# A change to a kernel

A Trainium2 kernel in raw Bass. Each change is traced through the code before it is run; then its result is given, and at the end why.

## The inputs

From the reference program:

~~~python
kernel_name = 'mk_metaformer_d4_conv_nhwc384_r4_c60a18'
~~~

The reference program's inputs, by name, type and shape:

~~~text
x: float32 [16, 16, 16, 96]
L0_conv_Wqkv: float32 [96, 288]
L0_conv_bqkv: float32 [288]
L0_conv_Wm: float32 [96, 96]
L0_conv_bm: float32 [96]
L0_conv_rel_table: float32 [49, 3]
L0_ffn_W1: float32 [384, 96]
L0_ffn_b1: float32 [384]
L0_ffn_W2: float32 [96, 384]
L0_ffn_b2: float32 [96]
L1_conv_w_qkv: float32 [96, 288]
L1_conv_w_out: float32 [96, 96]
L1_conv_b_out: float32 [96]
L1_ffn_gate_w: float32 [96, 4]
L1_ffn_gate_b: float32 [4]
L1_ffn_w1: float32 [4, 96, 384]
L1_ffn_b1: float32 [4, 384]
L1_ffn_w2: float32 [4, 384, 96]
L1_ffn_b2: float32 [4, 96]
L2_conv_w_pw1: float32 [96, 192]
L2_conv_star_scale: float32 [1]
L2_conv_star_bias: float32 [1]
L2_conv_w1: float32 [2, 8, 24, 24]
L2_conv_b1: float32 [2, 8, 24]
L2_conv_w2: float32 [2, 8, 24, 24]
L2_conv_b2: float32 [2, 8, 24]
L2_conv_w_pw2: float32 [192, 96]
L2_ffn_gate_w: float32 [96, 4]
L2_ffn_gate_b: float32 [4]
L2_ffn_w1: float32 [4, 96, 384]
L2_ffn_b1: float32 [4, 384]
L2_ffn_w2: float32 [4, 384, 96]
L2_ffn_b2: float32 [4, 96]
L3_conv_pwconv1_w: float32 [96, 192]
L3_conv_act1_scale: float32 [1]
L3_conv_act1_bias: float32 [1]
L3_conv_fc1_w: float32 [96, 24]
L3_conv_mlp_scale: float32 [1]
L3_conv_mlp_bias: float32 [1]
L3_conv_fc2_w: float32 [24, 768]
L3_conv_complex_weights: float32 [14, 8, 4, 2]
L3_conv_pwconv2_w: float32 [192, 96]
L3_ffn_gate_w: float32 [96, 4]
L3_ffn_gate_b: float32 [4]
L3_ffn_w1: float32 [4, 96, 384]
L3_ffn_b1: float32 [4, 384]
L3_ffn_w2: float32 [4, 384, 96]
L3_ffn_b2: float32 [4, 96]
~~~

## The kernel

This version passes the check below. Parts that the changes do not touch are left out, as marked.

~~~python
import numpy as np
import concourse.bass as bass
from concourse import mybir
from contextlib import ExitStack
F32 = mybir.dt.float32
F32R = mybir.dt.float32r
ALU = mybir.AluOpType
ACT = mybir.ActivationFunctionType
AX = mybir.AxisListType
P = 128
IMGS, HW, C = 16, 16, 96
TOK = IMGS * HW * HW
TILES = TOK // P
GT = 4
GROUPS = TILES // GT
GTOK = GT * P
HEADS, DH = 3, 32
QSCALE = DH ** -0.5
HID, EXP = 384, 4
# ... lines 20 to 36 left out
def program(nc, a, out):
    ctx = ExitStack()
    with ctx:
        def sb(name, shape, dt=F32):
            return ctx.enter_context(nc.sbuf_tensor(name, shape, dt))
        def sem(name):
            return ctx.enter_context(nc.semaphore(name))
        PS = ctx.enter_context(nc.psum_tensor("PS", [P, 8, 512], F32))
        def bank(i, n=512, rows=P):
            return PS[0:rows, i, 0:n]
        TB = bank(7, 512, C)
        GP = PS[:, 4, EXP * C:EXP * C + GT * 2 * EXP]
# ... lines 49 to 59 left out
        euler = sb("euler", [P, GT * EXP])
        XN = sb("XN", [P, GT, C])
        XH = [sb(f"XH{i}", [P, GTOK], F32R) for i in range(2)]
# ... lines 63 to 70 stand in the diff
        bm1 = sb("bm1", [P, 32])
        qT = sb("qT", [P, GTOK])
        V = sb("V", [P, GT, C])
        SC = sb("SC", [P, GT * HEADS * 64])
        mx = sb("mx", [P, HEADS * GT])
        PF = sb("PF", [P, HEADS, GT, P])
        PT = sb("PT", [P, HEADS, GTOK])
        sm = sb("sm", [P, HEADS * GT])
        rc = sb("rc", [P, HEADS * GT])
        OT = sb("OT", [C + 1, GTOK])
# ... lines 81 to 102 left out
        Y2 = sb("Y2", [P, FT, C])
        M1h = [sb(f"M1h{i}", [P, EXP * HID], F32R) for i in range(3)]
        M1l = [sb(f"M1l{i}", [P, EXP * HID], F32R) for i in range(3)]
# ... lines 106 to 111 stand in the diff
        GW = [sb(f"GW{i}", [P, 2 * EXP], F32R) for i in range(3)]
        gs = sb("gs", [P, GT, 2 * EXP])
        B2 = [sb(f"B2_{i}", [P, EXP, C]) for i in range(3)]
        GB = PF[:].rearrange("p h t j -> p (h t j)")[:, 0:GT * EXP * C].rearrange("p (t e c) -> p t e c", t=GT, e=EXP)
        H = [sb(f"H{i}", [P, CK, GTOK]) for i in range(2)]
# ... lines 117 to 136 left out
        BL, BK, BR = 8, 24, 32
# ... lines 138 to 140 left out
        hflat = [H[i][:, :, :].rearrange("p a b -> p (a b)") for i in range(2)]
        WID = (2 * P, MED)
        R, HH = ([hflat[0][:, o:o + GT * w].rearrange("p (t m) -> p t m", t=GT) for w in WID] for o in (0, 1024))
        XP = [hflat[0][:, o:o + 1152].rearrange("p (c i r n) -> p c i r n", c=2, i=2, r=2) for o in (2048, 3200)]
        O1 = hflat[0][:, 4352:4352 + 1152].rearrange("p (q n) -> p q n", q=4)
        Z = hflat[1][:, 4608:4608 + 1152].rearrange("p (c i r n) -> p c i r n", c=2, i=2, r=2)
        CL = hflat[1][:, 0:1152].rearrange("p (c n) -> p c n", c=2)
        ZX = hflat[1][:, 1152:2304].rearrange("p (c n) -> p c n", c=2)
        XF = [hflat[0][0:C, o:o + 1024].rearrange("p (c r i f) -> p c r i f", c=2, r=2, i=2) for o in (2048, 3200)]
        HA = hflat[0][:, 4352:4352 + GT * MED].rearrange("p (t m) -> p t m", t=GT)
        OF = [hflat[1][:, o:o + 1024].rearrange("p (c i n) -> p c i n", c=2, i=2) for o in (2304, 3840)]
        PF3 = hflat[1][:, 3456:3456 + 384].rearrange("p (i n) -> p i n", i=2)
        OU = hflat[1][:, 2304:2304 + 1152].rearrange("p (c i r n) -> p c i r n", c=2, i=2, r=2)
        PA = [hflat[1][:, o:o + GT * HEADS * 32] for o in (3072, 3456)]
        kT = hflat[0][:, 4608:4608 + HEADS * GTOK].rearrange("p (h t) -> p h t", h=HEADS)
        Y1 = [hflat[1][:, o:o + CH * FT * P].rearrange("p (c n) -> p c n", c=CH) for o in (0, CH * FT * P)]
        FX = hflat[1][:, 2 * CH * FT * P:2 * CH * FT * P + FT * C].rearrange("p (t c) -> p t c", t=FT)
# ... lines 158 to 164 stand in the diff
        YH = [hflat[0][:, o:o + CH * FT * P].rearrange("p (c n) -> p c n", c=CH) for o in (0, CH * FT * P)]
        cwx = sb("cwx", [112, 2 * NF])
        RB = sb("RB", [112, 3, 2 * HF])
# ... lines 168 to 181 left out
        RTm = sb("RTm", [C, 2, 4, NF])
        RT = [sb(f"RT{i}", [P, 4, C], F32R) for i in range(2)]
        MA = hflat[1][0:C, 0:1024].rearrange("p (q r n) -> p q r n", q=4, r=2)
# ... lines 185 to 191 stand in the diff
        xu = [sem(f"x_updated{i}") for i in range(8)]
        q_pe, k_pe, q_a, k_a, v_a, s_pe, sc_r, sc_a, mx_v, sub_v, exp_a = (
            sem(n) for n in ("q_pe", "k_pe", "q_a", "k_a", "v_a", "s_pe", "sc_r", "sc_a", "mx_v", "sub_v", "exp_a"))
        ptp_pe, pt_a, pt_v, tr_v, pv_pe, sum_v, rcp_v, nrm_v, ot_a, wo_pe = (
            sem(n) for n in ("ptp_pe", "pt_a", "pt_v", "tr_v", "pv_pe", "sum_v", "rcp_v", "nrm_v", "ot_a", "wo_pe"))
        ft_pe, fh_a, fl_v, fu_pe, y1_a, ab_v, gm1_v, gm2_v, g1_pe, g2_pe = (
            sem(n) for n in ("ft_pe", "fh_a", "fl_v", "fu_pe", "y1_a", "ab_v", "gm1_v", "gm2_v", "g1_pe", "g2_pe"))
        qs1_v, qs2_v, zero_p, y2_a = (sem(n) for n in ("qs1_v", "qs2_v", "zero_p", "y2_a"))
        fst_v, fag_p, fxn_p = (sem(n) for n in ("fst_v", "fag_p", "fxn_p"))
        cl_v, ge_a, fd_pe, y2_v = (sem(n) for n in ("cl_v", "ge_a", "fd_pe", "y2_v"))
        up_pe, gelu_a, dn_pe, gate_v, gexp_p, comb_v = (
            sem(n) for n in ("up_pe", "gelu_a", "dn_pe", "gate_v", "gexp_p", "comb_v"))
        part_v, row_d = sem("part_v"), sem("row_d")
        low_d = [sem(f"low_d{i}") for i in range(2)]
        h_pe, r_a, sq_a, h_v, dft_pe, xf_a, m1_pe, o1_a, m2_pe, z_a = (
            sem(n) for n in ("h_pe", "r_a", "sq_a", "h_v", "dft_pe", "xf_a", "m1_pe", "o1_a", "m2_pe", "z_a"))
        c_v, zx_p, o_v, fold_v, pp_pe, ps_a, id_pe = (sem(n) for n in ("c_v", "zx_p", "o_v", "fold_v", "pp_pe", "ps_a", "id_pe"))
        cw_pe, cw_a, w_pe, prod_v, y_p, pool_v, f1_pe, rt_a, rt_v, f2_pe, rt_pe, rt_x, le_a = (
            sem(n) for n in ("cw_pe", "cw_a", "w_pe", "prod_v", "y_p", "pool_v", "f1_pe", "rt_a", "rt_v", "f2_pe",
                             "rt_pe", "rt_x", "le_a"))
        cw_v, rt_h, sq2_a = sem("cw_v"), sem("rt_h"), sem("sq2_a")
        dc_a = sem("dc_a")
        stored, rt_m, gb_p, pad_v = (sem(n) for n in ("stored", "rt_m", "gb_p", "pad_v"))
# ... lines 215 to 236 left out
        def has(g, n, least=0, most=GROUPS - 1):
            return not isinstance(g, int) or least <= g + n <= most
        HALF = (slice(0, P // 2), slice(P // 2, P))
        def after(eng, s, value):
            if not (isinstance(value, int) and value <= 0):
                eng.wait_ge(s, value)
# ... lines 243 to 273 left out
        def _(sp):
            with nc.allow_non_contiguous_dma(reason="small weights"):
# ... lines 276 to 299 left out
                def stack(e, g):
                    p = g % 2
                    sp.wait_ge(lo_v, 8 * (2 + 2 * e) + g + 1)
                    for j in range(3):
                        if j > 0:
                            sp.dma_start(XS[p][j][0:C].bitcast(F32), XH[p][0:C, :].bitcast(F32)).then_inc(low_d[p], 16)
                        sp.dma_start(XS[p][j][C:P].bitcast(F32), XL[p][j * 32:j * 32 + 32, :].bitcast(F32)).then_inc(low_d[p], 16)
                expert_rows(0)
                for _ in range(1):
# ... lines 309 to 337 left out
                    for k in range(2):
                        for r in range(2):
                            for h in range(2):
                                rows = slice(64 * h + BR * k, 64 * h + BR * k + BK)
# ... lines 342 to 347 left out
                    for k in range(2):
                        for r in range(2):
                            for o in range(2):
                                rows, cols = (slice(64 * x + BR * k, 64 * x + BR * k + BK) for x in (r, o))
# ... lines 352 to 376 left out
            for g in range(GROUPS):
                sp.wait_ge(xu[7], g + 1)
# ... lines 379 to 382 left out
        def _(pool):
# ... lines 384 to 388 left out
            def normalise(m, eps, n, have, part, x, xn, turned, done):
                def rows(v):
# ... lines 391 to 403 left out
                pool.tensor_tensor(xn, x, rows(mean), ALU.subtract).then_inc(part, 1)
# ... lines 405 to 409 left out
                pool.tensor_tensor(xn, xn, rows(rs), ALU.mult).then_inc(done, 1)
# ... lines 411 to 418 left out
            def moe(phase, k, e):
                def body(g, p):
# ... lines 421 to 436 left out
                    if has(g, 0):
# ... lines 438 to 440 left out
                        pool.tensor_tensor(x, x, GB[:, :, 0, :], ALU.add).then_inc(xu[phase], 1)
# ... lines 442 to 485 left out
            mixer_walk(pool, mixer3, -1)
            moe(7, 6, 2)
        @block.scalar
# ... lines 489 to 500 stand in the diff
                act.dma_start(WM[1][C:C + 1, :], a["L1_conv_b_out"].rearrange("(a n) -> a n", a=1)).then_inc(watt, 16)
            def prep_hi(m, p, ups=None):
                act.wait_ge(tp_pe, m + 1)
                if ups is None:
                    after(act, xt_used, m - 1)
# ... lines 506 to 511 stand in the diff
                   .then_inc(fh_a, 1)
            def attention(phase, ka):
                bs = 32 if ka == 0 else 64
                def body(g, p):
# ... lines 516 to 521 stand in the diff
                            act.wait_ge(ptp_pe, 2 * g + u + 1)
                            act.activation(PTC[:, u * 6 * bs:(u + 1) * 6 * bs], bank(u, 6 * bs), ACT.Copy).then_inc(pt_a, 1)
# ... lines 524 to 529 stand in the diff
                        if ka == 1:
                            act.activation(OT[0:C, :].rearrange("c (r w q) -> c w r q", w=2, q=8),
                                           PS[0:C, 0:2, 0:GTOK // 2].rearrange("c w (r q) -> c w r q", q=8), ACT.Copy).then_inc(ot_a, 1)
# ... lines 533 to 554 stand in the diff
                        act.wait_ge(xt_used, m + 2)
                        act.activation(V[:].rearrange("p t c -> p (t c)"), bank(VW, GT * C), ACT.Copy).then_inc(v_a, 1)
                    if has(g, 3, 2, PREPS[phase]):
                        prep_hi(m + 3, 1 - p)
                attention_walk(act, body, ka)
            act.wait_ge(bias_v, 2)
            act.wait_ge(ms_v, 1)
            for h in range(HEADS):
                ins = act.activation(kT[C:P, h, :].rearrange("p (r j) -> p r j", j=32),
# ... lines 564 to 569 stand in the diff
                    c, u = j // 2, j % 2
                    act.wait_ge(fu_pe, 6 * q + j + 1)
                    after(act, ge_a, 3 * (q - 1))
                    act.activation(Y1[q % 2][:, c, u * 3 * P:(u + 1) * 3 * P], bank(j % 3, 3 * P), ACT.Identity,
                                   bias=b1c[:, c:c + 1]).then_inc(y1_a, 1)
            def ffn_out(q):
                act.wait_ge(fd_pe, 2 * q + 2)
                after(act, xu[1], q)
                act.activation(Y2[:].rearrange("p (u t) c -> p u (t c)", u=2), PS[:, 3:5, 0:3 * C], ACT.Copy).then_inc(y2_a, 1)
            ffn_y1(0)
            ffn_hi(1)
            for q in range(FG):
                if q + 1 < FG:
                    ffn_y1(q + 1)
                if q + 2 < FG:
# ... lines 585 to 590 stand in the diff
                    act.wait_ge(cl_v, 3 * q + c + 1)
                    after(act, fd_pe, 2 * (q - 1))
                    act.activation(YH[q % 2][:, c, :], Y1[q % 2][:, c, :], ACT.Gelu, scale=qs[:, 0:1]).then_inc(ge_a, 1)
            act.wait_ge(q_pe, 9)
            act.activation(qT[0:C, :], bank(0, 512, C), ACT.Copy, scale=QSCALE).then_inc(q_a, 1)
            act.wait_ge(k_pe, 9)
            act.activation(KT[0:C, :], bank(1, 512, C), ACT.Copy).then_inc(k_a, 1)
# ... lines 598 to 600 left out
            def moe(phase, k, e):
# ... lines 602 to 606 left out
                def body(g, p):
# ... lines 608 to 617 left out
                    if closing(g, phase) and phase == 5:
# ... lines 619 to 624 left out
                        mix_image(-1, 1, 0)
# ... lines 626 to 629 left out
            def mix_relu(kc, k, g):
# ... lines 631 to 634 left out
                for i in range(2):
                    if i == 1:
                        act.wait_ge(xt_used, 8 * k + g + 2)
                    ts = slice(2 * i, 2 * i + 2)
                    act.activation(R[kc][:, ts, :], bank(h_bank(kc, g, i), 2 * WID[kc]).rearrange("p (t m) -> p t m", t=2), ACT.Relu)\
                       .then_inc(r_a, 1)
            def mix_star(g, i):
                ts = slice(2 * i, 2 * i + 2)
                act.wait_ge(r_a, 2 * (8 + g + 1) + i + 1)
                act.activation(R[1][:, ts, :], R[1][:, ts, :], ACT.Square).then_inc(sq_a, 1)
# ... lines 645 to 648 left out
            def mix_square(g):
                for i in range(2):
                    ts = slice(2 * i, 2 * i + 2)
                    act.wait_ge(r_a, 2 * (g + 1) + i + 1)
                    act.activation(R[0][:, ts, :], R[0][:, ts, :], ACT.Square).then_inc(sq2_a, 1)
            def mix_spectrum(g, p):
                for n, j in enumerate(BY_IMAGE):
# ... lines 656 to 658 left out
                    act.activation(XP[1 - p][:, c, i, :, :], bank(dft_bank(g, j), 2 * FR).rearrange("p (r n) -> p r n", r=2), ACT.Copy,
                                   scale=SBc[0][:, 0:1]).then_inc(dc_a, 1)
# ... lines 661 to 663 left out
            def mix_image(g, p, i):
                act.wait_ge(dft_pe, 4 * (8 + g + 1) + 2 * i + 2)
                after(act, prod_v, 8 * g)
                act.activation(XF[1 - p][:, :, :, i, :], bank(dft3_bank(g, i), 512, C).rearrange("p (c r f) -> p c r f", c=2, r=2), ACT.Copy)\
                   .then_inc(xf_a, 2)
            def mix_out(kc, g):
# ... lines 670 to 672 left out
                act.activation(PF3, PS[:, PBK, 0:4 * C].rearrange("p (i n) -> p i n", i=2), ACT.Copy).then_inc(ps_a, 2)
# ... lines 674 to 695 left out
            def routing_relu(i, n=2):
                w = n // 2
                act.wait_ge(f1_pe, i + w)
                act.activation(hr[:, 0:n], TB[0:24, 0:n], ACT.Relu, scale=1.0 / (HW * HW)).then_inc(rt_a, w)
# ... lines 700 to 705 left out
            def routing_hi(i, p):
                act.wait_ge(rt_pe, i + 1)
                after(act, w_pe, 4 * (i - 1))
                for row in (0, 64):
                    ins = act.activation(RT[p][row:row + NF, :, :].rearrange("p q c -> p (q c)"),
                                         bank(route_bank(i), 4 * C, NF), ACT.Copy)
                ins.then_inc(rt_h, 1)
            def complex_weights():
                for j in range(4):
                    act.wait_ge(cw_pe, j + 1)
                    act.activation(CW[:, 2 * j * HF:2 * (j + 1) * HF], bank(CWB[j], 2 * HF, NF), ACT.Copy,
                                   scale=-1.0 if j == 3 else 1.0).then_inc(cw_a, 1)
# ... lines 718 to 720 left out
            def mixer3(g, p):
# ... lines 722 to 728 left out
                if has(g, -1):
                    mix_out(1, g - 1)
                if has(g, 1):
# ... lines 732 to 742 stand in the diff
        @block.vector
        def _(dve):
            for i in range(3):
                dve.memset(GBr[i][:, EXP:], 0.0)
# ... lines 747 to 752 stand in the diff
            dve.memset(onesf[:], 1.0).then_inc(ms_v, 1)
            def halves(hi, lo, src, count):
                dve.tensor_copy(hi, src).then_inc(split_v, 1)
                dve.wait_ge(split_v, count + 1)
                dve.tensor_tensor(lo, src, hi.bitcast(F32), ALU.subtract).then_inc(split_v, 1)
            def prep_stats(m, n, prev, this):
                if isinstance(n, int) and n >= GROUPS:
                    dve.wait_ge(this, n - GROUPS + 1)
                    n = n - GROUPS
                elif isinstance(prev, tuple):
# ... lines 763 to 765 left out
                after(dve, xn_p, m)
                for t in range(GT):
                    ins = dve.bn_stats(stats[:, t, :], xt(n, t))
# ... lines 769 to 774 stand in the diff
                    dve.tensor_reduce(pl[:, p, :], TB.rearrange("p (i n) -> p i n", i=2), AX.X, ALU.add).then_inc(pool_v, 1)
            def x6(q):
                return X[:, q * FT * C:(q + 1) * FT * C].rearrange("p (t c) -> p t c", t=FT)
# ... lines 778 to 782 left out
            def ffn_lo(q):
                dve.wait_ge(fh_a, q + 1)
                dve.tensor_tensor(FL[0:C, :].rearrange("p (u n) -> p u n", u=2), PS[0:C, FT_BANKS[min(q, 1)], 0:3 * P],
# ... lines 786 to 790 left out
            def attention(phase, ka, prev):
                bs = 32 if ka == 0 else 64
                scv = SC[:, 0:GT * HEADS * bs].rearrange("p (u j) -> p u j", j=bs)
                if ka == 0:
                    scu = SC[:, 0:GT * HEADS * bs].rearrange("p (a v j) -> p a v j", a=2, j=bs)
                    S = scores(0).rearrange("p u t h j -> p u (t h) j")
                    top = mx[:].rearrange("p (u v) -> p u v", u=2)
                else:
                    scu = SC[:, 0:GT * HEADS * bs].rearrange("p (t h j) -> p t h j", t=GT, j=bs)
                    S = scores(1)
                    top = mx[:].rearrange("p (t h) -> p t h", t=GT)
                upd = xu[phase]
                def body(g, p):
# ... lines 804 to 808 left out
                    if has(g, 1):
                        dve.wait_ge(s_pe, n + 2)
# ... lines 811 to 816 left out
                        dve.tensor_tensor(scu, S, top.unsqueeze(3).to_broadcast(list(S.shape)), ALU.subtract).then_inc(sub_v, 1)
# ... lines 818 to 820 left out
                    if has(g, 1):
# ... lines 822 to 826 left out
                        if ka == 1:
                            after(dve, ptp_pe, 2 * g + 2)
                            dve.tensor_tensor(PFC.rearrange("p (u j) -> p u j", j=bs), scv,
                                              rc[:].unsqueeze(2).to_broadcast([P, HEADS * GT, bs]), ALU.mult).then_inc(nrm_v, 1)
                        else:
# ... lines 832 to 835 left out
                            dve.transpose(PA[1 - p], SC[:, 0:GT * HEADS * bs]).then_inc(tr_v, 1)
                    if ka == 0 and isinstance(g, int):
# ... lines 838 to 841 left out
                        if g == 5:
                            weight_signs()
                            dve.wait_ge(xn_p, 8)
                            dve.wait_ge(xu[0], 2)
# ... lines 846 to 853 left out
                    if ka == 1 and isinstance(g, int) and g == GROUPS:
# ... lines 855 to 857 left out
            prep_stats(0, 0, (x_zero, 16), None)
            dve.wait_ge(w_bias, 48)
            for k in range(2):
                cols = slice(16 * k, 16 * k + 16)
                ins = dve.tensor_tensor(BI[C:P, :, cols], BI[C:P, :, cols], bm0[C:P, cols].unsqueeze(1).to_broadcast([P - C, HEADS, 16]), ALU.mult)
            ins.then_inc(bias_v, 1)
            dve.wait_ge(bias_v, 1)
            dve.tensor_tensor(BI[C:P], BI[C:P], bm1[C:P].unsqueeze(1).to_broadcast([P - C, HEADS, 32]), ALU.add).then_inc(bias_v, 1)
            dve.wait_ge(w_id, 16)
# ... lines 867 to 877 stand in the diff
            dve.tensor_copy(w1t[:], bank(1, HID, C)).then_inc(wt_v, 1)
            dve.wait_ge(wt_pe, 2)
            dve.tensor_copy(w2t[:], bank(2, CH * C).rearrange("p (c o) -> p c o", c=CH)).then_inc(wt_v, 1)
# ... lines 881 to 887 left out
            def weight_means():
                dve.wait_ge(wt_pe, 3)
                dve.tensor_scalar(gmean[:, 0:FG], bank(3, FG), 1.0 / (gs1 * C), None, ALU.mult)
                dve.tensor_scalar(gmean[:, 8:8 + FG], PS[:, 3, 16:16 + FG], 1.0 / (gs2 * HID), None, ALU.mult).then_inc(wt_v, 1)
            def weight_below():
                dve.wait_ge(wt_v, 5)
                for g in range(FG):
                    c1, c2 = slice(g * gs1, (g + 1) * gs1), slice(g * gs2, (g + 1) * gs2)
# ... lines 896 to 898 left out
            def weight_signs():
                dve.wait_ge(wt_v, 6)
                for g in range(FG):
                    c1, c2 = slice(g * gs1, (g + 1) * gs1), slice(g * gs2, (g + 1) * gs2)
# ... lines 903 to 906 left out
            def expert_weights(i):
# ... lines 908 to 910 left out
                halves(M1h[i][0:C], M1l[i][0:C], raw[0:C], EW[i])
# ... lines 912 to 933 left out
            def second_row(r):
                dve.wait_ge(g2_pe, 2 * r + 1)
                dve.tensor_reduce(gmx[:, 1:2], PS[0:1, 7, 256:256 + P], AX.X, ALU.max).then_inc(gm2_v, 1)
            def second_scale(r):
                dve.wait_ge(g2_pe, 2 * r + 2)
                dve.tensor_scalar(qe[:, 1:2], PS[:, 7, 384:385], QEPS, 1.0 / QB, ALU.add, ALU.mult).then_inc(qs2_v, 1)
# ... lines 940 to 945 left out
                dve.scalar_tensor_tensor(x6(r), Y2[:], qs[:, 1:2], x6(r), ALU.mult, ALU.add).then_inc(xu[1], 1)
            ffn_stats(2)
            for q in range(FG):
# ... lines 949 to 967 left out
                dve.tensor_reduce(gmx[:, 0:1], PS[0:1, 7, 0:P], AX.X, ALU.max).then_inc(gm1_v, 1)
# ... lines 969 to 976 left out
                dve.tensor_scalar(qe[:, 0:1], PS[:, 7, P:P + 1], QEPS, 1.0 / QB, ALU.add, ALU.mult).then_inc(qs1_v, 1)
# ... lines 978 to 991 left out
            def gating_head(b, m, b_layer):
                dve.wait_ge(xt_used, m + 1)
# ... lines 994 to 1088 left out
            def mix_x(kc, g, upd):
                dve.wait_ge(id_pe, 8 * kc + g + 1)
                dve.tensor_tensor(xg(g), xg(g), bank(IB[kc], GT * C), ALU.add).then_inc(upd, 1)
# ... lines 1092 to 1158 left out
            def mixer3(g, p):
# ... lines 1160 to 1173 left out
                if has(g, 3, 2, PREPS[6]):
                    prep_stats(m + 3, g + 3, xu[5], xu[6])
# ... lines 1176 to 1181 left out
                if prep:
                    prep_lo(m + 2, p, g + 2 if has(g, 2, 2) else None)
                if has(g, 0):
# ... lines 1185 to 1196 stand in the diff
            moe(7, 6, 2)
        @block.tensor
        def _(pe):
            def three(o, wh, wl, xh, xl):
# ... lines 1201 to 1213 stand in the diff
                if extra:
                    after(pe, *extra)
                for t in range(GT):
                    o = turned(m)[:, t * P:(t + 1) * P]
                    if windows:
                        o = o.rearrange("p (h r c) -> p r h c", h=2, r=8)
                    ins = pe.transpose(o, XN[:, t, :], ident[:])
                ins.then_inc(tp_pe, 1)
            def weight_turns():
                pe.wait_ge(wffn, 16 * 4)
                for c in range(CH):
                    ins = pe.transpose(PS[0:C, 1, c * P:(c + 1) * P], w1raw[:, c, :], ident[:])
                ins.then_inc(wt_pe, 1)
                for c in range(CH):
                    ins = pe.transpose(PS[:, 2, c * C:(c + 1) * C], w2raw[:, c * P:(c + 1) * P], ident[0:C, 0:C])
                ins.then_inc(wt_pe, 1)
            def weight_sums():
                pe.wait_ge(wt_v, 3)
                pe.matmul(PS[:, 3, 0:FG], onesf[0:C, :], gsum[0:C, 0:FG], start=True, stop=True)
                pe.matmul(PS[:, 3, 16:16 + FG], onesf[:], gsum2[:, 0:FG], start=True, stop=True).then_inc(wt_pe, 1)
            def ffn_turn(q):
                pe.wait_ge(fxn_p, q + 1)
                after(pe, fl_v, q)
                for t in range(FT):
                    ins = pe.transpose(PS[0:C, FT_BANKS[min(q, 1)].start + t // 3, (t % 3) * P:(t % 3 + 1) * P], FX[:, t, :], ident[:])
                ins.then_inc(ft_pe, 1)
            def ffn_up(q, j):
                c, u = j // 2, j % 2
                if j == 0:
                    pe.wait_ge(fl_v, q + 1)
                after(pe, y1_a, 6 * q + j - 2)
# ... lines 1245 to 1250 stand in the diff
                k = C + 1 if ka == 0 else C
                bs = 32 if ka == 0 else 64
                def body(g, p):
                    n, m = 8 * ka + g, 8 * ka + g
                    more = has(g, 1)
                    if ka == 0 and isinstance(g, int) and g == GROUPS - 1:
                        pe.wait_ge(q_a, GROUPS)
                        pe.wait_ge(k_a, GROUPS)
                        pe.wait_ge(ot_a, GROUPS - 1)
                        ffn_turn(0)
                    if more:
                        pe.wait_ge(q_a, n + 2)
                        pe.wait_ge(k_a, n + 2)
                        if has(g, 0):
                            pe.wait_ge(sub_v, n + 1)
                        if isinstance(g, int) and g == -1:
                            if ka == 0:
                                pe.wait_ge(bias_v, 3)
                                pe.wait_ge(bias_a, 1)
                        for t in range(GT):
                            for w in range(P // bs):
                                rows, ts = slice(w * bs, (w + 1) * bs), slice(t * P + w * bs, t * P + (w + 1) * bs)
                                if ka == 0:
                                    ins = pe.matmul(scores(0)[rows, t // 2, t % 2], qT[:, ts], kT[:, :, ts], start=True, stop=True)
                                else:
                                    for h in range(HEADS):
                                        hs = slice(h * DH, (h + 1) * DH)
                                        ins = pe.matmul(scores(1)[rows, t, h], qT[hs, ts], KT[hs, ts], start=True, stop=True)
                        ins.then_inc(s_pe, 1)
                    if has(g, 0):
                        pe.wait_ge(v_a, n + 1)
                        if ka == 1:
                            pe.wait_ge(nrm_v, n + 1)
                            after(pe, ot_a, n)
                            for u in range(2):
                                for v in range(2 * HEADS):
                                    for rows in HALF:
                                        o = (2 * HEADS * u + v) * bs
                                        ins = pe.matmul(PS[rows, u, v * bs:(v + 1) * bs], PFC[rows, o:o + bs], ident[rows, rows], start=True, stop=True)
# ... lines 1290 to 1292 left out
                    if has(g, -1):
                        if not has(g, 0):
                            pe.wait_ge(xu[phase], g - 1)
                        pe.wait_ge(ot_a, n)
                        for t in range(GT):
                            for rows in HALF:
# ... lines 1299 to 1304 stand in the diff
                        elif isinstance(g, int) and g == GROUPS - 1:
                            pe.wait_ge(fl_v, 1)
                        if not has(g, -1):
                            after(pe, ot_a, n)
                            if ka == 0:
                                pe.wait_ge(wt_v, 5)
                        for t in range(GT):
                            if ka == 1:
                                for w, keys in enumerate(HALF):
                                    for h in range(HEADS):
                                        rows = slice(h * DH, (h + 1) * DH)
                                        ins = pe.matmul(PS[rows, w, t * bs:(t + 1) * bs], V[keys, t, rows],
                                                        PTC[keys, (t * HEADS + h) * bs:(t * HEADS + h + 1) * bs], start=True, stop=True)
                            else:
                                for q in range(P // bs):
                                    keys = slice(q * bs, (q + 1) * bs)
                                    for h in range(HEADS):
                                        rows = slice(h * DH, (h + 1) * DH)
# ... lines 1323 to 1353 stand in the diff
                        pe.wait_ge(ot_a, GROUPS)
                        for j in range(6):
                            ffn_up(0, j)
                attention_walk(pe, body, ka)
            pe.wait_ge(w_id, 16)
            prep_turn(0)
# ... lines 1360 to 1362 left out
            pe.wait_ge(xu[0], GROUPS)
            def down(q, t):
# ... lines 1365 to 1367 left out
                for rows in HALF:
                    pe.matmul(PS[rows, 3 + t // 3, (t % 3) * C:(t % 3 + 1) * C], onesf[:, rows], b2bc[:], start=True, stop=False)
                for c in range(CH):
                    for rows in HALF:
                        ins = pe.matmul(PS[rows, 3 + t // 3, (t % 3) * C:(t % 3 + 1) * C],
                                        YH[q % 2][:, c, t * P + rows.start:t * P + rows.stop],
# ... lines 1374 to 1376 left out
            def second_max(r):
                pe.wait_ge(gm2_v, 2 * r + 1)
                pe.wait_ge(qs1_v, 2 * min(r + 2, FG) - 1)
                pe.transpose(PS[0:1, 7, 256:256 + P], am1[:, 1:2], ident[:]).then_inc(g2_pe, 1)
            def second_scale(r):
                pe.wait_ge(gm2_v, 2 * r + 2)
                pe.matmul(PS[:, 7, 384:385], onesf[0:1, :], gmx[:, 1:2], start=True, stop=True).then_inc(g2_pe, 1)
            def first_products():
                x = XH[0], XL[0]
                def weights(i):
# ... lines 1387 to 1398 stand in the diff
                if q == FG:
                    first_products()
                for t in range(FT):
                    if more:
# ... lines 1403 to 1408 left out
                    if t == 3:
# ... lines 1410 to 1413 left out
                        if q == FG - 1:
                            pe.wait_ge(fl_v, FG)
                            prep_turn(8, True)
                        if q < FG:
                            pe.wait_ge(gm1_v, 2 * q + 1)
                            after(pe, qs2_v, 2 * r + 1)
                            pe.transpose(PS[0:1, 7, 0:P], am1[:, 0:1], ident[:]).then_inc(g1_pe, 1)
                    if t == 5 and q < FG:
                        pe.wait_ge(gm1_v, 2 * q + 2)
                        pe.matmul(PS[:, 7, P:P + 1], onesf[0:1, :], gmx[:, 0:1], start=True, stop=True).then_inc(g1_pe, 1)
                    if output and t >= 3:
                        down(q - 1, t)
            prep_turn(9, True)
# ... lines 1427 to 1431 left out
            def moe(phase, k, e, busy):
                def up(b, p, lo, hi, turned=None):
                    for c in range(lo, hi):
                        if isinstance(b, int) and b == 8 * e:
                            if c == busy:
                                pe.wait_ge(xu[phase - 1], GROUPS)
                            if c == 5:
                                pe.wait_ge(lo_v, 8 * k + 2)
                        if c == 11 and turned is not None:
                            pe.wait_ge(lo_v, turned)
# ... lines 1442 to 1448 left out
                    for c in range(lo, hi):
                        rows, cs = slice(c % 3 * 32, c % 3 * 32 + 32), slice(c * P, (c + 1) * P)
                        pe.matmul(bank(UB[c]), M1h[e][rows, cs], XL[p][rows, :], start=False, stop=True).then_inc(up_pe, 1)
                def gate(b, p):
                    after(pe, gate_v, NGV * b - NGV + 1)
                    for t in range(GT):
                        ts, o = slice(t * P, (t + 1) * P), 2 * t * EXP
                        pe.matmul(GP[:, o:o + 2 * EXP], XH[p][0:C, ts], GW[e][0:C], start=True, stop=False)
                        ins = pe.matmul(GP[:, o:o + EXP], XL[p][0:C, ts], GW[e][0:C, 0:EXP], start=False, stop=True)
                    ins.then_inc(xt_used, 1)
                def down(b, g, p, t):
                    Y = bank(4 + t % 2, EXP * C)
                    if t == 0:
                        if isinstance(g, int) and g == 0:
                            pe.wait_ge(xu[phase - 1], GROUPS)
# ... lines 1464 to 1473 left out
                def body(g, p):
# ... lines 1475 to 1496 left out
                    if has(g, 1):
                        pe.wait_ge(lo_v, m + 2)
# ... lines 1499 to 1518 left out
            def mix_h(kc, k, g, p):
                m = 8 * k + g
                pe.wait_ge(lo_v, m + 2)
                for t in range(GT):
                    ts = slice(t * P, (t + 1) * P)
# ... lines 1524 to 1527 left out
                ins.then_inc(xt_used, 1)
# ... lines 1529 to 1566 left out
            def first_mlp(g, p):
                for c in range(2):
                    for r in range(2):
                        for h in range(2):
                            rows = slice(64 * h, 64 * h + 64)
# ... lines 1572 to 1640 left out
            def mixer3(g, p):
                def weights(order):
                    for n in order:
                        pe.matmul(bank(WB[n], 8 * HF, C), RT[p][:, BY_IMAGE[n], :], CWS[:], start=True, stop=True).then_inc(w_pe, 1)
# ... lines 1645 to 1650 left out
                if has(g, 0):
                    pe.wait_ge(rt_x, 2 if isinstance(g, int) and g == 0 else g + 1)
# ... lines 1653 to 1666 left out
                if has(g, -1):
                    if not has(g, 0):
                        pe.wait_ge(xu[6], g - 1)
# ... lines 1670 to 1740 left out
    both = np.stack([inv2, inv2 * np.array([1, -1])[:, None, None]], 0)
    k["k_idft"] = both.reshape(2, 2, P, P).transpose(2, 1, 0, 3).reshape(P, 4, P)
    return {n: np.ascontiguousarray(v, dtype=np.float32) for n, v in k.items()}
def bias_rows(table):
    c = np.stack(np.meshgrid(np.arange(4), np.arange(4), indexing="ij")).reshape(2, -1)
    d = (c[:, :, None] - c[:, None, :] + 3).transpose(1, 2, 0)
    rows = table[d[..., 0] * 7 + d[..., 1]].transpose(0, 2, 1)
# ... lines 1748 to 1761 left out
~~~

## The check

Each version is built for the chip and then run in the instruction-level simulator with its race detector on. The run must end, and the outputs must be finite and agree with the reference within bounds. A version can fail by a data race, a semaphore race, a deadlock, NaN or inf, wrong values, a read of memory that it has not written, or a refusal by the build. The simulator fills memory that was never written with NaN and refuses most reads of bytes that still belong to an earlier tile.

## Change 1, to the kernel above

~~~diff
--- before.py
+++ after.py
@@ -63,8 +63,9 @@
         XL = [sb(f"XL{i}", [P, GTOK], F32R) for i in range(2)]
         raw = sb("raw", [P, EXP * HID])
         onesf = sb("onesf", [P, P])
-        WAh = [sb(f"WAh{i}", [P, 3 * C], F32R) for i in range(2)]
-        WAl = [sb(f"WAl{i}", [P, 3 * C], F32R) for i in range(2)]
+        WAh = [sb(f"WAh{i}", [P, 2 * C], F32R) for i in range(2)]
+        WAl = [sb(f"WAl{i}", [P, 2 * C], F32R) for i in range(2)]
+        WV = [sb(f"WV{i}", [C + 1, C]) for i in range(2)]
         WM = [sb(f"WM{i}", [C + 1, C]) for i in range(2)]
         BI = sb("BI", [P, HEADS, 32])
         bm0 = sb("bm0", [P, 32])
@@ -106,6 +107,7 @@
         M2 = [sb(f"M2_{i}", [P, CK, C]) for i in range(3)]
         B1 = [sb(f"B1_{i}", [P, CK]) for i in range(3)]
         X4 = sb("X4", [P, GTOK], F32R)
+        xv0 = sb("xv0", [C + 1, GTOK])
         XS = [[XH[0][:], FHL[:, 0:GTOK], FHL[:, GTOK:2 * GTOK]], [XH[1][:], FHL[:, 2 * GTOK:3 * GTOK], X4[:]]]
         GWr = [sb(f"GWr{i}", [P, EXP]) for i in range(3)]
         GBr = [sb(f"GBr{i}", [P, 2 * EXP]) for i in range(3)]
@@ -158,7 +160,8 @@
         FT_BANKS = (slice(0, 2), slice(5, 7))
         def turned(m):
             return bank(5 if isinstance(m, int) and m in (8, 9) else 7, 512, C)
-        KB, QB1, VW = (4, 5), 4, 6
+        XV = [xv0[:], hflat[0][:, 2304:2304 + GTOK]]
+        QB01, KB, VW = (5, 4), (4, 5), 6
         KT = hflat[0][:, 4608:4608 + GTOK]
         PFC = PF[:].rearrange("p h t j -> p (h t j)")[:, 0:GT * HEADS * 64]
         PTC = PT[:].rearrange("p h t -> p (h t)")[:, 0:GT * HEADS * 64]
@@ -185,7 +188,7 @@
         MB = hflat[1][0:C, 1152:2176].rearrange("p (q r n) -> p q r n", q=4, r=2)
         xin, x_first, watt, wffn, wmoe, wfft = (sem(n) for n in ("xin", "x_first", "watt", "wffn", "wmoe", "wfft"))
         ms_p, ms_v, split_v = (sem(n) for n in ("ms_p", "ms_v", "split_v"))
-        w_id, w_qkv, w_bias, x_zero, bias_v, bias_a = (sem(n) for n in ("w_id", "w_qkv", "w_bias", "x_zero", "bias_v", "bias_a"))
+        w_id, w_qkv, w_bias, x_zero, bias_v, bias_a, xv_a = (sem(n) for n in ("w_id", "w_qkv", "w_bias", "x_zero", "bias_v", "bias_a", "xv_a"))
         wt_pe, wt_v, wm_s = sem("wt_pe"), sem("wt_v"), sem("wm_s")
         st_v, ag_p, xn_p = (sem(n) for n in ("st_v", "ag_p", "xn_p"))
         tp_pe, hi_a, lo_v, xt_used = (sem(n) for n in ("tp_pe", "hi_a", "lo_v", "xt_used"))
@@ -489,12 +492,15 @@
         def _(act):
             with nc.allow_non_contiguous_dma(reason="small weights"):
                 act.dma_start(ident[:], a["k_ident"]).then_inc(w_id, 16)
-                act.dma_start(raw[0:C, 0:3 * C], a["L0_conv_Wqkv"]).then_inc(w_qkv, 16)
-                act.dma_start(raw[C:C + 1, 0:3 * C], a["L0_conv_bqkv"].rearrange("(a n) -> a n", a=1)).then_inc(w_qkv, 16)
+                act.dma_start(raw[0:C, 0:2 * C], a["L0_conv_Wqkv"][:, 0:2 * C]).then_inc(w_qkv, 16)
+                act.dma_start(raw[C:C + 1, 0:2 * C], a["L0_conv_bqkv"].rearrange("(a n) -> a n", a=1)[:, 0:2 * C]).then_inc(w_qkv, 16)
                 act.dma_start(BI[C:P], a["L0_conv_rel_table"]).then_inc(w_bias, 16)
                 act.dma_start(bm0[C:P], a["k_bm0"]).then_inc(w_bias, 16)
                 act.dma_start(bm1[C:P], a["k_bm1"]).then_inc(w_bias, 16)
-                act.dma_start(raw[0:C, 3 * C:6 * C], a["L1_conv_w_qkv"]).then_inc(watt, 16)
+                act.dma_start(raw[0:C, 2 * C:4 * C], a["L1_conv_w_qkv"][:, 0:2 * C]).then_inc(watt, 16)
+                act.dma_start(WV[0][0:C, :], a["L0_conv_Wqkv"][:, 2 * C:3 * C]).then_inc(watt, 16)
+                act.dma_start(WV[0][C:C + 1, :], a["L0_conv_bqkv"].rearrange("(a n) -> a n", a=1)[:, 2 * C:3 * C]).then_inc(watt, 16)
+                act.dma_start(WV[1][0:C, :], a["L1_conv_w_qkv"][:, 2 * C:3 * C]).then_inc(watt, 16)
                 act.dma_start(WM[0][0:C, :], a["L0_conv_Wm"]).then_inc(watt, 16)
                 act.dma_start(WM[0][C:C + 1, :], a["L0_conv_bm"].rearrange("(a n) -> a n", a=1)).then_inc(watt, 16)
                 act.dma_start(WM[1][0:C, :], a["L1_conv_w_out"]).then_inc(watt, 16)
@@ -506,6 +512,9 @@
                 else:
                     act.wait_ge(up_pe, ups)
                 act.activation(XH[p][0:C, :], turned(m), ACT.Copy).then_inc(hi_a, 1)
+            def whole(m, p):
+                after(act, xt_used, m - 1)
+                act.activation(XV[p][0:C, :], turned(m), ACT.Copy).then_inc(xv_a, 1)
             def ffn_hi(q):
                 act.wait_ge(ft_pe, q + 1)
                 act.activation(FH[0:C, :].rearrange("p (u n) -> p u n", u=2), PS[0:C, FT_BANKS[min(q, 1)], 0:3 * P], ACT.Copy)\
@@ -516,6 +525,9 @@
                     n, m = 8 * ka + g, 8 * ka + g
                     if ka == 0 and isinstance(g, int) and g == GROUPS - 1:
                         ffn_hi(0)
+                    if has(g, 2, 1):
+                        act.wait_ge(lo_v, m + 3)
+                        whole(m + 2, p)
                     if has(g, 0) and ka == 1:
                         after(act, pv_pe, n)
                         for u in range(2):
@@ -524,6 +536,23 @@
                     if has(g, 1):
                         act.wait_ge(sub_v, n + 2)
                         act.activation(SC[:, 0:GT * HEADS * bs], SC[:, 0:GT * HEADS * bs], ACT.Exp).then_inc(exp_a, 1)
+                    def copy_keys():
+                        after(act, s_pe, n + 2)
+                        if ka == 1:
+                            act.wait_ge(q_pe, n + 3)
+                            act.activation(qT[0:C, :], bank(QB01[1], 512, C), ACT.Copy, scale=QSCALE).then_inc(q_a, 1)
+                        act.wait_ge(k_pe, n + 3)
+                        if ka == 1:
+                            act.activation(KT[0:C, :], bank(KB[1], 512, C), ACT.Copy).then_inc(k_a, 1)
+                        else:
+                            for h in range(HEADS):
+                                rows = slice(h * DH, (h + 1) * DH)
+                                ins = act.activation(kT[rows, h, :], PS[rows, KB[0], :], ACT.Copy)
+                            ins.then_inc(k_a, 1)
+                            act.wait_ge(q_pe, n + 3)
+                            act.activation(qT[0:C, :], bank(QB01[0], 512, C), ACT.Copy, scale=QSCALE).then_inc(q_a, 1)
+                    if ka == 0 and has(g, 2):
+                        copy_keys()
                     if has(g, 0):
                         act.wait_ge(pv_pe, n + 1)
                         after(act, wo_pe, n)
@@ -533,22 +562,8 @@
                         else:
                             act.activation(OT[0:C, :].rearrange("c (t q j) -> c q t j", t=GT, q=4),
                                            PS[0:C, 0:4, 0:GTOK // 4].rearrange("c q (t j) -> c q t j", t=GT), ACT.Copy).then_inc(ot_a, 1)
-                    if has(g, 2) and not (ka == 1 and isinstance(g, int) and g == -2):
-                        after(act, s_pe, n + 2)
-                        if ka == 1:
-                            act.wait_ge(q_pe, n + 3)
-                            act.activation(qT[0:C, :], bank(QB1, 512, C), ACT.Copy, scale=QSCALE).then_inc(q_a, 1)
-                        act.wait_ge(k_pe, n + 3)
-                        if ka == 1:
-                            act.activation(KT[0:C, :], bank(KB[1], 512, C), ACT.Copy).then_inc(k_a, 1)
-                        else:
-                            for h in range(HEADS):
-                                rows = slice(h * DH, (h + 1) * DH)
-                                ins = act.activation(kT[rows, h, :], PS[rows, KB[0], :], ACT.Copy)
-                            ins.then_inc(k_a, 1)
-                        if ka == 0:
-                            act.wait_ge(q_pe, n + 3)
-                            act.activation(qT[0:C, :], bank(0, 512, C), ACT.Copy, scale=QSCALE).then_inc(q_a, 1)
+                    if ka == 1 and has(g, 2) and g > -2:
+                        copy_keys()
                     if ka == 0 and isinstance(g, int) and g == -2:
                         prep_hi(1, 1)
                     if has(g, 1):
@@ -564,6 +579,8 @@
                                      BI[C:P, h, :].unsqueeze(1).to_broadcast([P - C, GTOK // 32, 32]), ACT.Copy)
             ins.then_inc(bias_a, 1)
             prep_hi(0, 0)
+            act.wait_ge(lo_v, 1)
+            whole(0, 0)
             attention(0, 0)
             def ffn_y1(q):
                 for j in range(6):
@@ -585,6 +602,7 @@
                     ffn_hi(q + 2)
                 if q == FG - 1:
                     prep_hi(8, 0)
+                    whole(8, 0)
                 if q > 0:
                     ffn_out(q - 1)
                 for c in range(CH):
@@ -732,11 +750,10 @@
                     mix_star(g, 1)
                 if has(g, 1, 2):
                     routing_hi(g + 1, 1 - p)
-                if has(g, 1):
-                    mix_image(g, p, 0)
                 if has(g, 2, 2):
                     routing_relu(g + 2)
                 if has(g, 1):
+                    mix_image(g, p, 0)
                     mix_image(g, p, 1)
             mixer_walk(act, mixer3, 0)
             moe(7, 6, 2)
@@ -747,6 +764,7 @@
             dve.memset(kT[0:C], 0.0)
             for i in range(2):
                 dve.memset(XH[i][C:C + 1, :].bitcast(F32), 1.0)
+                dve.memset(XV[i][C:C + 1, :], 1.0)
             dve.memset(OT[C:C + 1, :], 1.0)
             dve.memset(qc[:, 0:1], QCLIP)
             dve.memset(qc[:, 1:2], -QCLIP)
@@ -769,6 +787,8 @@
                 ins.then_inc(st_v, 1)
             def prep_lo(m, p, pool=None):
                 dve.wait_ge(hi_a, m + 1)
+                if isinstance(m, int) and m == 8:
+                    dve.wait_ge(xv_a, 9)
                 dve.tensor_tensor(XL[p][0:C, :], turned(m), XH[p][0:C, :].bitcast(F32), ALU.subtract).then_inc(lo_v, 1)
                 if pool is not None:
                     after(dve, f1_pe, pool - 1)
@@ -867,11 +887,11 @@
             dve.tensor_copy(qT[C:P, :].rearrange("p (r j) -> p r j", j=32),
                             ident[C:P, C:P].unsqueeze(1).to_broadcast([P - C, GTOK // 32, 32])).then_inc(bias_v, 1)
             dve.wait_ge(w_qkv, 32)
-            halves(WAh[0][0:C + 1], WAl[0][0:C + 1], raw[0:C + 1, 0:3 * C], 0)
+            halves(WAh[0][0:C + 1], WAl[0][0:C + 1], raw[0:C + 1, 0:2 * C], 0)
             prep_stats(1, 1, (x_first, 16), None)
             prep_lo(0, 0)
-            dve.wait_ge(watt, 16 * 5)
-            halves(WAh[1][0:C], WAl[1][0:C], raw[0:C, 3 * C:6 * C], 2)
+            dve.wait_ge(watt, 16 * 8)
+            halves(WAh[1][0:C], WAl[1][0:C], raw[0:C, 2 * C:4 * C], 2)
             gs1, gs2 = HID // FG, C // FG
             s2 = sg2[:].rearrange("p (c o) -> p c o", c=CH)
             dve.wait_ge(wt_pe, 1)
@@ -1185,12 +1205,12 @@
                     products((2, 3))
                 if has(g, 1):
                     mix_halves(1, g, 1)
-                if has(g, -1):
-                    mix_x(1, g - 1, xu[6])
                 if has(g, 1, 2):
                     routing_out(g + 1, 1 - p)
                 if has(g, 2, 2):
                     routing_star(g + 2)
+                if has(g, -1):
+                    mix_x(1, g - 1, xu[6])
                 if isinstance(g, int) and g == 0:
                     zero_rows(1, OF)
             mixer_walk(dve, mixer3, 0)
@@ -1201,13 +1221,12 @@
                 pe.matmul(o, wh, xh, start=True, stop=False)
                 pe.matmul(o, wh, xl, start=False, stop=False)
                 return pe.matmul(o, wl, xh, start=False, stop=True)
-            def terms(o, w, x, k, moving):
+            def terms(o, w, x, k):
                 wh, wl = w
                 xh, xl = x
-                for a, b, rows, first, last in ((wh, xh, k, True, False), (wh, xl, C, False, False), (wl, xh, k, False, True)):
-                    ins = pe.matmul(o, a[0:rows], b[0:rows], start=first, stop=last) if moving else \
-                        pe.matmul(o, b[0:rows], a[0:rows], start=first, stop=last)
-                return ins
+                pe.matmul(o, wh[0:k], xh[0:k], start=True, stop=False)
+                pe.matmul(o, wh[0:C], xl[0:C], start=False, stop=False)
+                return pe.matmul(o, wl[0:k], xh[0:k], start=False, stop=True)
             def prep_turn(m, windows=False, extra=None):
                 pe.wait_ge(xn_p, m + 1)
                 after(pe, lo_v, m)
@@ -1245,6 +1264,12 @@
                 w, us = W1B[0:C, c * P:(c + 1) * P], slice(u * 3 * P, (u + 1) * 3 * P)
                 pe.matmul(bank(j % 3, 3 * P), w, FH[0:C, us], start=True, stop=False)
                 pe.matmul(bank(j % 3, 3 * P), w, FL[0:C, us], start=False, stop=True).then_inc(fu_pe, 1)
+            def values(ka, x, k):
+                for t in range(GT):
+                    for rows in HALF:
+                        ins = pe.matmul(PS[rows, VW, t * C:(t + 1) * C], x[0:k, t * P + rows.start:t * P + rows.stop], WV[ka][0:k, :],
+                                        start=True, stop=True)
+                ins.then_inc(xt_used, 1)
             def attention(phase, ka):
                 def weights(i):
                     return WAh[ka][:, i * C:(i + 1) * C], WAl[ka][:, i * C:(i + 1) * C]
@@ -1299,6 +1324,18 @@
                                 ins = pe.matmul(PS[rows, 6, t * C:(t + 1) * C], OT[:, t * P + rows.start:t * P + rows.stop],
                                                 WM[ka][:], start=True, stop=True)
                         ins.then_inc(wo_pe, 1)
+                    def keys_of():
+                        x = XH[p], XL[p]
+                        pe.wait_ge(lo_v, m + 3)
+                        if ka == 0:
+                            terms(bank(KB[0], 512, C), weights(1), x, k).then_inc(k_pe, 1)
+                        if more:
+                            pe.wait_ge(sub_v, n + 2)
+                        terms(bank(QB01[ka], 512, C), weights(0), x, k).then_inc(q_pe, 1)
+                        if ka == 1:
+                            terms(bank(KB[1], 512, C), weights(1), x, k).then_inc(k_pe, 1)
+                    if ka == 0 and has(g, 2):
+                        keys_of()
                     if has(g, 0):
                         if ka == 1:
                             pe.wait_ge(pt_a, 2 * g + 2)
@@ -1323,31 +1360,21 @@
                                         ins = pe.matmul(PS[rows, q, t * bs:(t + 1) * bs], V[keys, t, rows],
                                                         PA[p][keys, (t * HEADS + h) * bs:(t * HEADS + h + 1) * bs], start=True, stop=True)
                         ins.then_inc(pv_pe, 1)
-                    if has(g, 2) and not (ka == 1 and isinstance(g, int) and g == -2):
-                        x = XH[p], XL[p]
-                        pe.wait_ge(lo_v, m + 3)
-                        if ka == 1:
-                            pe.wait_ge(sub_v, n + 2)
-                            terms(bank(QB1, 512, C), weights(0), x, k, True).then_inc(q_pe, 1)
-                        terms(bank(KB[ka], 512, C), weights(1), x, k, True).then_inc(k_pe, 1)
-                        if ka == 0:
-                            if has(g, 0):
-                                pe.wait_ge(ot_a, n + 1)
-                            terms(bank(0, 512, C), weights(0), x, k, True).then_inc(q_pe, 1)
+                    if ka == 1 and has(g, 2) and g > -2:
+                        keys_of()
                     if ka == 0 and isinstance(g, int) and g == -2:
                         weight_turns()
-                        prep_turn(1)
+                        prep_turn(1, extra=(xv_a, 1))
                     if more and not (ka == 1 and isinstance(g, int) and g == -1):
-                        xh, xl = XH[1 - p], XL[1 - p]
                         if has(g, -1):
                             pe.wait_ge(xu[phase], g)
-                        for t in range(GT):
-                            ts = slice(t * P, (t + 1) * P)
-                            ins = terms(PS[:, VW, t * C:(t + 1) * C], weights(2), (xh[:, ts], xl[:, ts]), k, False)
-                        ins.then_inc(xt_used, 1)
+                        elif ka == 0:
+                            pe.wait_ge(watt, 16 * 8)
+                        values(ka, XV[1 - p], k)
                     if ka == 0 and isinstance(g, int) and g == -1:
                         weight_sums()
                     if has(g, 3, 2, PREPS[phase]):
+                        pe.wait_ge(xv_a, min(m + 3, 16) if isinstance(m, int) else m + 3)
                         prep_turn(m + 3, ka == 1 and has(g, 3))
                     if ka == 0 and isinstance(g, int) and g == GROUPS - 1:
                         pe.wait_ge(wt_v, 7)
@@ -1387,12 +1414,9 @@
                     return WAh[1][:, i * C:(i + 1) * C], WAl[1][:, i * C:(i + 1) * C]
                 pe.wait_ge(lo_v, 9)
                 pe.wait_ge(y1_a, 6 * FG)
-                terms(bank(0, 512, C), weights(0), x, C, True).then_inc(q_pe, 1)
-                terms(bank(1, 512, C), weights(1), x, C, True).then_inc(k_pe, 1)
-                for t in range(GT):
-                    ts = slice(t * P, (t + 1) * P)
-                    ins = terms(PS[:, VW, t * C:(t + 1) * C], weights(2), (XH[0][:, ts], XL[0][:, ts]), C, False)
-                ins.then_inc(xt_used, 1)
+                terms(bank(0, 512, C), weights(0), x, C).then_inc(q_pe, 1)
+                terms(bank(1, 512, C), weights(1), x, C).then_inc(k_pe, 1)
+                values(1, XV[0], C)
             ffn_turn(1)
             for q in range(FG + 1):
                 r, more, output = q - 2, q + 1 < FG, 0 < q
~~~

### Trace

1. Hunks in order.
 - WAh/WAl shrink to 2*C columns; WV[0..1] ([97,96]) and xv0 ([97,512]) are new.
 - XV = xv0 and hflat[0][:, 2304:2816]. QB1 becomes QB01 = (5,4); KB stays (4,5).
 - New semaphore xv_a. QKV DMAs are split, with three more `watt` DMAs.
 - ACT: `whole(m, p)` copies turned(m) to XV[p]; called for 0, for 8, and for m+2 at the start of each attention body. `copy_keys` moves before the OT copy for ka 0.
 - ACT and DVE mixer3: blocks reordered.
 - DVE: memsets of the XV ones rows; prep_lo(8) waits xv_a; `watt` count 8.
 - PE: `terms` loses `moving`; `values` makes V by plain fp32 matmuls; `keys_of` moves; xv_a waits stand before prep_turn; first_products uses values.

2. Space and weights. Per partition xv0 adds 2048 bytes and WV 768, while WAh/WAl free 4*384 = 1536: net 1280 bytes. The whole total cannot be formed. `watt` is incremented by L1 qkv (1), WV (3), WM[0] (2), WM[1] (1) and its bias row (1): 8, which agrees with `16 * 8`. raw[0:C, 2C:4C] is filled by the L1 DMA and read after that wait; raw[0:97, 0:2C] is covered by `w_qkv, 32`. Closed.

3. Operands of `values`. Both are plain fp32: lhsT XV[0:k, 64 tokens], rhs WV[ka][0:k, :], output 64 rows by 96 columns in bank 6. Start partitions are 0 or 64. Row 96 of XV is memset by DVE before the later DVE work that feeds lo_v, and ka 1 reads only k = C rows. WV[1] row 96 is never written but never read. Legal and initialised.

4. Does XV[1] collide with YH[1]? YH[1] begins at CH*FT*P = 2304 for CH = 3 and FT = 6, so it overlaps. In FFN, gelu writes YH[1] after cl_v, downstream of ffn_up, which PE issues after the last phase-0 `values`. The Trainium skill's TensorE page states that matmuls start and complete in program order. At the other end, `whole(9, 1)` waits lo_v 10, which descends from tp_pe 10; `prep_turn(9, True)` stands after every `down(q - 1, t)`. Ordered both ways.

5. Is XV written before PE reads it? ka 0, g = -1: values reads XV[0], and prep_turn(1) waited xv_a 1 at g = -2. g = 0: XV[1], with xv_a 2 waited at g = -1. g = 5 reads group 6; if the phase-0 prep ends at group 7, xv_a 7 was waited at g = 4. g = 6 reads group 7: PE waits `q_a, n + 2` = 8, and that increment is in ACT's body g = 5 behind whole(7), on the strict FIFO ACT queue. Group 8: prep_lo(8) waits xv_a 9 and first_products waits lo_v 9. The contents hold.

6. Reuse of XV[p] and XH[p]. whole(m) waits xt_used m-1, the increment of values(m-2), the last reader of the same slot. XH of that group was read by keys_of one body earlier on PE, so prep_hi remains safe.

7. The transposed bank itself. turned(m) is bank 7, except bank 5 for m = 8 and 9. It now has a third reader, `whole`. For ordinary m, `act.wait_ge(lo_v, m + 3)` puts whole(m+2) after DVE's read, and PE waits xv_a m+3 before prep_turn(m+3) rewrites bank 7. Good. For m = 8, whole(8) precedes DVE's read through `dve.wait_ge(xv_a, 9)`, and prep_turn(9) waits lo_v 9. Good, also against two engines in bank 5.

8. m = 9: who writes bank 5 next, and does that writer wait for whole(9)? In ka = 1, g = -1: m = 7, p = 1, so has(-1,2,1) holds. ACT runs `act.wait_ge(lo_v, m + 3)` (10), then whole(9,1), reading bank(5,512,C). PE in the same body, n = 7:
 - `more`: waits q_a 9 and k_a 9, incremented by ACT's copies printed before attention 1, hence before whole(9). Scores are issued, s_pe 9.
 - has(g,0) and has(g,-1) are false, so the pt_a, ot_a and v_a waits are absent.
 - keys_of: has(-1,2) and g > -2 hold. It waits lo_v 10 and sub_v n+2 = 9, writes q into bank QB01[1] = 4, then `terms(bank(KB[1], 512, C), weights(1), x, k)` into bank 5.
 - Only afterwards comes the wait xv_a 10 before prep_turn(10).

9. Does lo_v 10 or sub_v 9 cover whole(9)? prep_lo(9) waits hi_a 10, so the older prep_hi(9) read of bank 5 is covered, and DVE's own read is covered by lo_v. In prep_lo the xv_a wait exists only for `m == 8`. lo_v 10 is itself the event that releases whole(9), so it cannot follow it. sub_v 9 comes from DVE after s_pe 9; the ACT instruction on its far side is Exp, which waits sub_v and stands behind whole(9). No printed edge runs from whole(9) to PE's bank-5 write. Some DVE lines around the subtraction are left out, but the diff adds no xv_a wait there.

10. Could timing excuse it? PE and ACT both wait for lo_v 10; PE then also waits for sub_v 9. ACT reads 512 columns of bank 5; PE runs three q matmuls and then starts k in that bank. Nothing orders them. The Trainium skill's PSUM page says a TensorE write and a ScalarE read in one bank and quadrant must be guarded by semaphore, as the hardware does not arbitrate. The old block wrote bank 5 after lo_v 10 too, but then prep_hi and prep_lo were the only readers. So this is a new unordered pair.

11. Remaining places. In ka 0, q now lands in bank 5 and k in 4 while turned is bank 7, so the pair does not recur; q waits sub_v n+2, and k's bank is released by PE's k_a wait at the start of the body. For ka 1, g >= 0, whole reads bank 7, so only group 9 is exposed. At g = -2 in ka 0, ACT's copy_keys waits k_pe 1 and PE's keys_of waits lo_v 1, available before the body: no cycle. The early lo_v wait in ACT for later g depends on where DVE's attention body calls prep_lo, which is left out. `g > -2` with a loop value depends on unseen walk code. The mixer reorder rests on banks and bodies left out.

12. The clear fault is whole(9) on ACT reading PSUM bank 5 while PE's k product of group 9 overwrites it, with no ordering edge on any schedule. A deadlock through an unseen prep_lo position is only possible. The forecast is a data race on PSUM bank 5 at the opening of the second attention.

Verdict before the run: it fails with a data race (chance of passing: 12 in 100).

### Result

The version failed with a data race.

~~~text
PsumBankConflict: PSUM bank conflict (core 0): PE WRITE(PS) and the earlier Activation READ(PS) both use PSUM bank 5, partitions 0-31, and nothing orders them: the earlier instruction is Activation instruction #150 and engine PE is only synchronized with Activation instructions through #149.
Prior Instruction I-2450 : ACT Activation wait:S[xt_used]>=8 out=[dt.float32@H0_set+2304:[[6144, 96], [1, 512]]] in=[dt.float32@PS_set+2560:[[4096, 96], [1, 512]], 0, 1, 0] func=ActivationFunctionType.Copy  update:S[xv_a]++1
Current Instruction I-8936 :  PE Matmult out=[dt.float32@PS_set+2560:[[4096, 96], [1, 512]]] in=[dt.float32r@XH1_set:[[512, 96], [1, 512]], dt.float32r@WAh1_set+96:[[192, 96], [1, 96]]] start_tensor_calc=True stop_tensor_calc=False tile_size=(128, 128) tile_position=(0, 0) 
~~~

## Trying a fix

Steps 8 to 10 found it. The Activation READ is `whole(9, 1)`: `xt_used` >= 8, output at H0 offset 2304. The PE WRITE is the first k matmul of group 9 (XH1, WAh1 offset 96) into bank 5. PE needs `xv_a` at 10 just before that product; other groups are turned through bank 7.

~~~diff
--- before.py
+++ after.py
@@ -1334,4 +1334,6 @@
                         terms(bank(QB01[ka], 512, C), weights(0), x, k).then_inc(q_pe, 1)
                         if ka == 1:
+                            if isinstance(g, int) and g == -1:
+                                pe.wait_ge(xv_a, 10)
                             terms(bank(KB[1], 512, C), weights(1), x, k).then_inc(k_pe, 1)
                     if ka == 0 and has(g, 2):
~~~

The tenth `xv_a` increment belongs to whole(9), so PE cannot overwrite bank 5 before that read ends. whole(9) needs only `lo_v` 10 and `xt_used` 8, both reached without the k product, so no cycle arises. Later increments follow the counted one on the same queue. The remaining risk is a second fault hidden behind this one: ACT's early `lo_v` waits in later groups, or the reordered mixer blocks, whose banks are partly left out. Chance of passing: 77 in 100.

The patched version passed the check.

The pass confirms that the PE wait orders bank 5 and adds no deadlock; the patched version was not run on a chip. It cures the fault. It gives up the overlap of group 9's k product with `whole(9, 1)`, and keeps the change. The cause says "other groups are turned through bank 7", but `m in (8, 9)` sends group 8 to bank 5 too; `dve.wait_ge(xv_a, 9)` covers it.

## Why change 1 failed

Two engines must not use one PSUM bank and quadrant with nothing ordering them; the rule is the message's own. The kernel before the change had only `prep_hi` and `prep_lo` as readers of `turned(9)`, and `lo_v` 10 follows both. The Trainium skill's PSUM page says the hardware does not arbitrate: an overlap raises `PSUM_COLLISION`, and colliding readers mostly get wrong data. A late copy would also read k in place of group 9.

The trace in hindsight. Steps 7 to 9 decided it: the third reader of `turned`, bank 5 for m = 9, and the absence of any edge to the k product. The deadlock that step 12 held possible through an unseen `prep_lo` position did not occur: the patched version keeps the early `lo_v` wait and ends. The same pass settles, in the simulator, the `g > -2` doubt and the mixer reorder of step 11, which rested on left-out lines.

To carry over. When a change adds a second copy out of a PSUM bank on another engine, list every later writer of that bank, including exceptional bank choices such as m = 8 and 9, and check that each writer in a quadrant that the copy reads is ordered after the copy's completion. A wait on the copy's own semaphore does this, and so does a wait on an event that follows the copy, as `lo_v` 9 follows `whole(8, 0)`. A wait on the event that releases the copy does not.
